# A change to a kernel

A Trainium2 kernel in raw Bass for eight cores. Each change is traced through the code before it is run; then its result is given, and at the end why.

## The inputs

From the reference program:

~~~python
kernel_name = 'mk_seq_preln_d1_jaxref_1024_656095'
def setup_inputs(seed: int = 0):
    np.random.seed(seed)
    _w = jnp.asarray
    def _L0_attn_setup():
        import jax, jax.numpy as jnp
        import numpy as np
        B, S, D = (4, 2048, 1024)
        KD, VD = (1024, 1024)
        key = jax.random.key(seed)
        ks = jax.random.split(key, 9)
        sc_in = 1.0 / np.sqrt(D)
        sc_v = 1.0 / np.sqrt(VD)
        return {'x': jax.random.normal(ks[0], (B, S, D), dtype=jnp.float32), 'Wq': jax.random.normal(ks[1], (KD, D), dtype=jnp.float32) * sc_in, 'bq': jax.random.normal(ks[2], (KD,), dtype=jnp.float32) * 0.01, 'Wk': jax.random.normal(ks[3], (KD, D), dtype=jnp.float32) * sc_in, 'bk': jax.random.normal(ks[4], (KD,), dtype=jnp.float32) * 0.01, 'Wv': jax.random.normal(ks[5], (VD, D), dtype=jnp.float32) * sc_in, 'bv': jax.random.normal(ks[6], (VD,), dtype=jnp.float32) * 0.01, 'Wo': jax.random.normal(ks[7], (D, VD), dtype=jnp.float32) * sc_v, 'bo': jax.random.normal(ks[8], (D,), dtype=jnp.float32) * 0.01}
    _L0_attn_in = _L0_attn_setup()
    def _L0_ffn_setup():
        import jax, jax.numpy as jnp
        import numpy as np
        DIM = 1024
        def _reference_tuple_inner(x, W_r, W_k, W_v, mu_r, mu_k):
            B, T, C = x.shape
            x_prev = jnp.concatenate([jnp.zeros((B, 1, C), x.dtype), x[:, :-1, :]], axis=1)
            xr = mu_r * x + (1.0 - mu_r) * x_prev
            xk = mu_k * x + (1.0 - mu_k) * x_prev
            r = jax.nn.sigmoid(jnp.einsum('btc,dc->btd', xr, W_r))
            k = jnp.einsum('btc,dc->btd', xk, W_k)
            k_act = jnp.square(jax.nn.relu(k))
            out = r * jnp.einsum('btc,dc->btd', k_act, W_v)
            new_state = x[:, -1, :]
            return (out, new_state)
        key = jax.random.key(seed)
        ks = jax.random.split(key, 6)
        B, T, C = (8, 2048, DIM)
        x = jax.random.normal(ks[0], (B, T, C), dtype=jnp.float32)
        s = 1.0 / np.sqrt(C)
        W_r = jax.random.uniform(ks[1], (C, C), jnp.float32, -s, s)
        W_k = jax.random.uniform(ks[2], (C, C), jnp.float32, -s, s)
        W_v = jax.random.uniform(ks[3], (C, C), jnp.float32, -s, s)
        mu_r = jax.random.uniform(ks[4], (C,), jnp.float32)
        mu_k = jax.random.uniform(ks[5], (C,), jnp.float32)
        return {'x': x, 'W_r': W_r, 'W_k': W_k, 'W_v': W_v, 'mu_r': mu_r, 'mu_k': mu_k}
    _L0_ffn_in = _L0_ffn_setup()
    _d = {
        "L0_attn_x": _L0_attn_in["x"],
        "L0_attn_Wq": _L0_attn_in["Wq"],
        "L0_attn_bq": _L0_attn_in["bq"],
        "L0_attn_Wk": _L0_attn_in["Wk"],
        "L0_attn_bk": _L0_attn_in["bk"],
        "L0_attn_Wv": _L0_attn_in["Wv"],
        "L0_attn_bv": _L0_attn_in["bv"],
        "L0_attn_Wo": _L0_attn_in["Wo"],
        "L0_attn_bo": _L0_attn_in["bo"],
        "L0_ffn_W_r": _L0_ffn_in["W_r"],
        "L0_ffn_W_k": _L0_ffn_in["W_k"],
        "L0_ffn_W_v": _L0_ffn_in["W_v"],
        "L0_ffn_mu_r": _L0_ffn_in["mu_r"],
        "L0_ffn_mu_k": _L0_ffn_in["mu_k"],
    }
    _x0 = _d["L0_attn_x"]
    _d["L0_attn_x"] = jax.random.normal(jax.random.fold_in(jax.random.key(seed), 1), (8, 4096, 1024), dtype=_x0.dtype)
    del _x0
    return _d
~~~

## The kernel

This version passes the check below. Parts that the changes do not touch are left out, as marked.

~~~python
import numpy as np
import ml_dtypes
import concourse.bass as bass
import concourse.mybir as mybir
from concourse.bass_utils import run_bass_kernel_spmd
F32 = mybir.dt.float32
BF16 = mybir.dt.bfloat16
AF = mybir.ActivationFunctionType
OP = mybir.AluOpType
D = 1024
NCH = 8
KB = 1024
def build_core(S):
    nc = bass.Bass("TRN2", target_bir_lowering=False)
    assert S % 512 == 0 and S >= 1024
    NU = S // 512
    NBLK = S // 128
# ... lines 18 to 40 left out
    def bank(i):
        return ps.ap()[:, (i % 8) * 512:(i % 8 + 1) * 512]
# ... lines 43 to 49 stand in the diff
        return bank((5, 6, 7, 1, 2, 3, 4, 0)[g % 8])
# ... lines 51 to 54 left out
    c_idf = const("c_idf", [128, 128])
# ... lines 56 to 76 left out
    s_al = const("s_al", [128, 8])
    s_lp = const("s_lp", [128, 8])
    s_li = const("s_li", [128, 4])
# ... lines 80 to 82 left out
    def at(name, kb, shape, dtype=F32):
        per = int(np.prod(shape[1:])) * mybir.dt.size(dtype)
        off = base + int(kb * KB)
        assert off + per <= top, (name, off + per - top)
        return nc.alloc_sbuf_tensor_at(name, shape, dtype, offset=off)
    a_hi = at("a_hi", 0, [128, 8192], BF16)
    a_lo = at("a_lo", 16, [128, 8192], BF16)
    w_hi = [at("wq_hi", 32, [128, 8192], BF16), at("wk_hi", 64, [128, 8192], BF16),
            at("wv_hi", 96, [128, 8192], BF16), at("wo_hi", 128, [128, 8192], BF16)]
    w_lo = [at("wq_lo", 48, [128, 8192], BF16), at("wk_lo", 80, [128, 8192], BF16),
            at("wv_lo", 112, [128, 8192], BF16), at("wo_lo", 144, [128, 8192], BF16)]
    stg = [at(f"stg{i}", 160 + 4 * i, [128, 1024]) for i in range(4)]
    stq = [at(f"stq{i}", 96 + 4 * i, [128, 1024]) for i in range(16)]
# ... lines 96 to 120 left out
    V = [at("V0", 64, [128, 8192], BF16), at("V1", 48, [128, 8192], BF16)]
# ... lines 122 to 130 stand in the diff
           for w, kbs in (("wk2_", (0, 16)), ("wr_", (64, 80)),
# ... lines 132 to 135 left out
    xrf = at("xrf", 55, [128, 512])
# ... lines 137 to 143 left out
    xr = at("xr", 176, [128, 8192], BF16)
    sem = nc.alloc_semaphore
    c_ld = sem("c_ld")
# ... lines 147 to 154 stand in the diff
    pe_g = sem("pe_g")
    hi_g = sem("hi_g")
    ps_free = sem("ps_free")
# ... lines 158 to 172 left out
    pe_qk = sem("pe_qk")
# ... lines 174 to 182 stand in the diff
    gp_x1 = sem("gp_x1")
    x1_st = [sem(f"x1_st{i}") for i in range(4)]
# ... lines 185 to 194 left out
    ac_kh = sem("ac_kh")
# ... lines 196 to 201 stand in the diff
    dv_k2 = sem("dv_k2")
# ... lines 203 to 211 left out
    def g_m(i):
        if i < 4:
            return 16 + i
        if i < 8:
            return 21 + i
        return 29 + 2 * (i - 8)
# ... lines 218 to 223 left out
    def g_v(u, i):
        return g_u(u) + (16 if u + 1 < NU else 8) + i
    G_ALL = g_v(NU - 1, 7) + 1
    def hi_of(g):
        return g + 1 if g < 20 else g - 4
    chunks = []
# ... lines 230 to 233 left out
    NCK = len(chunks)
    items = []
# ... lines 236 to 238 left out
    NI = len(items)
    def first_chunk(g):
        return g * (g + 1) // 2
    def opens(i):
        return i // 4 == first_chunk(items[i][0])
    load_j, load_buf, load_nth, load_after, load_of = [], [], [], [], []
# ... lines 245 to 257 left out
    def loads(n):
        return 2 <= n < NCK and load_of[n] >= 2 and \
            load_of[n] not in load_of[:n]
    epi = [i for i, it in enumerate(items) if it[0] == it[1]]
    epi_no = {i: n for n, i in enumerate(epi)}
# ... lines 263 to 267 left out
    def load_t(e, g, q):
        e.wait_ge(st_t, 16 * (g + 1))
        if g >= 2:
            e.wait_ge(pe_qk, group_end(g - 2))
        cols = slice(q * 2048, (q + 1) * 2048)
        if g == 1:
            half = (t_1h, t_1l)[q // 2]
            out = half.ap()[:, (q % 2) * 2048:(q % 2 + 1) * 2048]
        else:
            out = (t_ev, t_od)[g % 2].ap()[:, cols]
        e.dma_start(out=out, in_=td.ap()[g][:, cols]).then_inc(t_ld[g % 2], 16)
    def load_k(e, m, q):
        j, b = load_j[m], load_buf[m]
        e.wait_ge(st_k[j % 2], 16 * (j // 2 + 1))
        if m >= 2:
            e.wait_ge(pe_qk, chunk_end(load_after[m]))
        cols = slice(q * 2048, (q + 1) * 2048)
        e.dma_start(out=K[b].ap()[:, cols], in_=kd.ap()[j][:, cols]
                    ).then_inc(k_ld[b], 16)
    def load_v(e, m, q):
        j, b = load_j[m], load_buf[m]
        e.wait_ge(st_v[0], 32 * (j + 1))
        e.wait_ge(st_v[1], 32 * (j + 1))
        if m >= 2:
            e.wait_ge(pe_pv, chunk_end(load_after[m]))
        e.dma_start(out=V[b].ap()[:, q * 2048:(q + 1) * 2048],
                    in_=vd.ap()[4 * j + q]).then_inc(v_ld[b], 16)
# ... lines 295 to 300 left out
    def w24(t, k, c0, n):
        return t.ap()[:, k * 1024 + c0:k * 1024 + c0 + n]
    def hl(t, k, off, c0, n):
        return t.ap()[:, k * 512 + off + c0:k * 512 + off + c0 + n]
# ... lines 305 to 310 left out
    def sync_prog(e):
        for p in range(16):
            e.dma_start(out=stq[p].ap(), in_=rows(W_NAMES[p % 2], p // 2)
                        ).then_inc(q_ld[p], 16)
        for dst, src in ((c_idb, idbd), (c_onb, onbd), (c_idf, idfd),
# ... lines 316 to 318 left out
        for p in range(16, 32):
# ... lines 320 to 326 stand in the diff
        def load_x(u):
            if u >= 2:
                e.wait_ge(pe_g, g_x(u - 2, 7) + 1)
# ... lines 330 to 332 left out
        e.wait_ge(pe_g, 16)
        load_x(0)
        load_x(1)
        def store_k(u):
# ... lines 337 to 352 stand in the diff
            if u == NU - 1:
                for q in range(4):
                    load_t(e, 0, q)
                e.wait_ge(pe_g, g_v(NU - 2, 7) + 1)
# ... lines 357 to 364 left out
                for q in range(4):
                    load_t(e, 1, q)
            e.wait_ge(ps_free, g_t(u, 7) + 1)
            e.dma_start(out=td.ap()[u], in_=tS.ap()).then_inc(st_t, 16)
            if u + 1 < NU:
                store_k(u + 1)
# ... lines 371 to 389 stand in the diff
            e.dma_start(out=f_w[2][h].ap(),
                        in_=wcd.ap()[2][:, h * 8192:(h + 1) * 8192]
# ... lines 392 to 399 stand in the diff
                if t == NBLK - 1:
# ... lines 401 to 408 left out
        for h in range(2):
            e.wait_ge(dv_y, h + 1)
            cols = slice(h * 512, (h + 1) * 512)
            e.dma_start(out=yr3[NBLK - 1][:, cols],
                        in_=x1r[(NBLK - 1) % 2].ap()[:, cols]
                        ).then_inc(y_st[(NBLK - 1) % 2], 16)
# ... lines 415 to 424 stand in the diff
                        ).then_inc(xin_ld0 if u == 0 else xin_ld, 16)
# ... lines 426 to 430 left out
    def tensor_prog(e):
# ... lines 432 to 438 stand in the diff
                         w24(w_hi[1], k, h * 512, 512), start=(k == 0),
                         stop=False)
                e.matmul(bank(g), w24(w_hi[0], k, m * 128, 128),
                         w24(w_lo[1], k, h * 512, 512), start=False,
                         stop=False)
                mm = e.matmul(bank(g), w24(w_lo[0], k, m * 128, 128),
                              w24(w_hi[1], k, h * 512, 512), start=False,
# ... lines 446 to 454 stand in the diff
                         w24(rl, k, h * 512, 512), start=False, stop=False)
                mm = e.matmul(bank(g), w24(ll, k, m * 128, 128),
                              w24(rh, k, h * 512, 512), start=False,
                              stop=(k == NCH - 1))
            mm.then_inc(pe_g, 1)
        for g in range(8, 16):
            product(g, w_hi[0], w_lo[0], w_hi[1], w_lo[1], g // 2, g % 2)
        def transposes(u, c):
            g = g_x(u, c)
            e.wait_ge(ln_y, u + 1)
            e.wait_ge(ps_free, g - 7)
            for b in range(4):
                mm = e.transpose(bank(g)[:, b * 128:(b + 1) * 128],
                                 xa[u % 2].ap()[:, b * 1024 + c * 128:
# ... lines 469 to 480 stand in the diff
                    g = 20 + n
                    sh, sl = ((u_h, u_l), (bp_h, bp_l))[n // 2]
                    cols = slice((n % 2) * 512, (n % 2 + 1) * 512)
                    e.wait_ge(ps_free, g - 7)
                    e.matmul(bank(g), c_onb.ap(), sh.ap()[:, cols],
                             start=True, stop=False)
                    e.matmul(bank(g), c_onb.ap(), sl.ap()[:, cols],
                             start=False, stop=True).then_inc(pe_g, 1)
                e.wait_ge(ps_free, 17)
# ... lines 490 to 498 left out
                e.matmul(o, c_onb.ap(), s_ccl.ap()[:, 0:1], start=False,
                         stop=True).then_inc(pe_g, 1)
            if i >= 8:
                transposes(0, i - 8)
        def scores(i):
            g, j, s, n = items[i]
# ... lines 505 to 514 stand in the diff
                c = s * 1024 + k * 128
                if g == 1:
                    th, tl = t_1h.ap()[:, c:c + 128], t_1l.ap()[:, c:c + 128]
                else:
                    t = (t_ev, t_od)[g % 2].ap()
                    th, tl = t[:, c:c + 128], t[:, 4096 + c:4096 + c + 128]
                e.matmul(out, th, hl(kk, k, 0, 0, n), start=(k == 0),
                         stop=False)
                e.matmul(out, th, hl(kk, k, 4096, 0, n), start=False,
                         stop=False)
# ... lines 525 to 530 stand in the diff
                g = g_t(u, mo)
                e.wait_ge(ps_free, g - 7)
                for k in range(NCH):
                    if mo == 0:
                        e.wait_ge(ps_free, g_x(u, k) + 1)
# ... lines 536 to 539 left out
                    mm = e.matmul(bank(g), w24(a_lo, k, mo * 128, 128),
                                  hl(y, k, 0, 0, 512), start=False,
                                  stop=(k == NCH - 1))
                mm.then_inc(pe_g, 1)
                if u + 1 < NU:
                    transposes(u + 1, mo)
            for i in range(8):
                b, h = i // 2, i % 2
                g = g_v(u, i)
                e.wait_ge(ps_free, g - 7)
                for k in range(NCH):
# ... lines 551 to 553 left out
                    e.matmul(bank(g), hl(y, k, 0, b * 128, 128),
                             w24(m_lo, k, h * 512, 512), start=False,
                             stop=False)
                    mm = e.matmul(bank(g), hl(y, k, 4096, b * 128, 128),
# ... lines 558 to 577 stand in the diff
                    vh = fw(v, kb, 0, h * 512, 512)
                    vl = fw(v, kb, 1024, h * 512, 512)
                    e.matmul(o, ph, vh, start=(kb == 0), stop=False)
                    e.matmul(o, ph, vl, start=False, stop=False)
                    mm = e.matmul(o, pl, vh, start=False, stop=last)
            mm.then_inc(pe_pv, 1)
        def bank_ready(g):
# ... lines 585 to 587 left out
            if p == 7:
# ... lines 589 to 595 stand in the diff
                return
# ... lines 597 to 607 left out
        def transposes2(u, c):
            g = c_x(u, c)
            if c == 0 or u > 0:
                e.wait_ge(f_y, u + 1)
# ... lines 612 to 618 stand in the diff
                mm = e.transpose(bank_f(g)[:, b * 128:(b + 1) * 128],
                                 xin[b].ap()[:, c * 128:(c + 1) * 128],
                                 c_idf.ap())
            mm.then_inc(pe_x2, 1)
        def keys(u, mo, k):
# ... lines 624 to 627 left out
            e.matmul(o, wh, hl(xk, k, 0, 0, 512), start=(k == 0), stop=False)
            e.matmul(o, wh, hl(xk, k, 4096, 0, 512), start=False, stop=False)
            mm = e.matmul(o, wl, hl(xk, k, 0, 0, 512), start=False,
# ... lines 631 to 644 stand in the diff
                for k in range(NCH):
# ... lines 646 to 664 left out
            def by_token(g, x, w, i, done):
                b, h = i // 2, i % 2
                for k in range(NCH):
# ... lines 668 to 673 left out
                    mm = e.matmul(bank_f(g), tl, wh, start=False,
                                  stop=(k == NCH - 1))
                mm.then_inc(done, 1)
# ... lines 677 to 683 stand in the diff
            if u == 0:
# ... lines 685 to 692 left out
    def vector_prog(e):
        def pair(kk):
            p = 2 * kk
            k = kk % 8
            t = 0 if kk < 8 else 2
# ... lines 698 to 703 stand in the diff
            e.wait_ge(w_h, p + 1)
            e.tensor_tensor(w24(w_lo[t], k, 0, 1024), s0.ap(),
# ... lines 706 to 712 stand in the diff
                e.wait_ge(c_b, 48)
            if kk < 8:
# ... lines 715 to 735 left out
            e.drain()
        def split(acc, h, l):
            e.tensor_copy(h, acc)
            e.drain()
            e.tensor_tensor(l, acc, h, op=OP.subtract).then_inc(w_spl, 1)
        def lo_of(g, out, hi):
            e.wait_ge(hi_g, hi_of(g))
            e.tensor_tensor(out, bank(g), hi, op=OP.subtract
                            ).then_inc(ps_free, 1)
# ... lines 745 to 750 stand in the diff
        split(acc_u.ap(), u_h.ap(), u_l.ap())
# ... lines 752 to 755 left out
        e.drain()
        e.tensor_copy(s_cch.ap()[:, 0:1], s_cc.ap())
        e.drain()
# ... lines 759 to 782 left out
        def ln_aggr(u):
            e.drain()
# ... lines 785 to 788 left out
        def ln_norm(u, b):
            if b == 0:
                e.wait_ge(ln_sq, u + 1)
                e.reciprocal(s_rinv.ap(), s_rst.ap())
                e.drain()
            y = xa[u % 2].ap()[:, b * 1024:(b + 1) * 1024]
            mm = e.tensor_scalar(y, y, s_mv.ap()[:, b * 2:b * 2 + 1],
                                 s_rinv.ap()[:, b:b + 1], op0=OP.subtract,
                                 op1=OP.mult)
            if b == 3:
                mm.then_inc(ln_y, 1)
            e.drain()
# ... lines 801 to 803 left out
            e.drain()
# ... lines 805 to 811 left out
        for h in range(2):
            e.wait_ge(pe_g, 21 + h)
            e.tensor_scalar(u_bc.ap()[:, h * 512:(h + 1) * 512], bank(20 + h),
                            1.0 / 32, None, op0=OP.mult).then_inc(ps_free, 1)
        for h in range(2):
            e.wait_ge(pe_g, 23 + h)
            e.tensor_tensor(c_bp.ap()[:, h * 512:(h + 1) * 512], bank(22 + h),
                            bob.ap()[:, h * 512:(h + 1) * 512], op=OP.add
                            ).then_inc(ps_free, 1)
        e.wait_ge(pe_g, 25)
        e.tensor_scalar(c_c0.ap(), bank(24)[:, 8:9], 1.0 / 32, None,
                        op0=OP.mult)
        e.tensor_copy(c_ce.ap(), bank(24)[:, 0:8]).then_inc(ps_free, 1)
# ... lines 825 to 833 left out
        for i in range(8, 16):
# ... lines 835 to 840 left out
            if NU > 1 and i in (14, 15):
# ... lines 842 to 847 stand in the diff
            e.wait_ge(ac_abs, i + 1)
            if j == g:
                e.tensor_tensor(a[:, n - 128:n], a[:, n - 128:n], c_mask.ap(),
                                op=OP.add)
                e.drain()
            if opens(i):
                phase[s] = 0
                start = 0.0
            else:
                start = s_nm.ap()[:, 2 * s + phase[s]:2 * s + phase[s] + 1]
                phase[s] = 1 - phase[s]
            if i >= 2:
                e.wait_ge(ac_p, i - 1)
            new = s_nm.ap()[:, 2 * s + phase[s]:2 * s + phase[s] + 1]
            e.tensor_scalar(js.ap()[:, 0:n], a[:, 0:n], -1.0, start,
                            op0=OP.mult, op1=OP.min, accum_out=new
                            ).then_inc(dv_st, 1)
        def accumulate(i):
            g, j, s, n = items[i]
            q = i % 2
            al = s_al.ap()[:, i % 8:i % 8 + 1]
            lp = s_lp.ap()[:, i % 8:i % 8 + 1]
            l = s_l.ap()[:, s:s + 1]
            o = o_sb.ap()[:, s * 1024:(s + 1) * 1024]
            prod = bank_pair(1 + 2 * q)
            e.wait_ge(ac_p, i + 1)
            if not opens(i):
                e.scalar_tensor_tensor(l, l, al, lp, op0=OP.mult, op1=OP.add)
            else:
                e.tensor_copy(l, lp)
            if j == g:
                e.drain()
                e.reciprocal(s_li.ap()[:, s:s + 1], l)
            e.wait_ge(pe_pv, i + 1)
            if opens(i) and g > 0:
                e.wait_ge(x1_st[s], 16 * g)
            if opens(i):
                e.tensor_copy(o, prod).then_inc(dv_o, 1)
            else:
                e.scalar_tensor_tensor(o, o, al, prod, op0=OP.mult,
                                       op1=OP.add).then_inc(dv_o, 1)
            if j == g and i < NI - 4:
                finished(i)
        def finished(i):
            s = items[i][2]
            t = epi_no[i]
            o = o_sb.ap()[:, s * 1024:(s + 1) * 1024]
            e.drain()
            e.wait_ge(xb_ld[t % 4], 16 * (t // 4 + 1))
            e.scalar_tensor_tensor(o, o, s_li.ap()[:, s:s + 1],
                                   xb[t % 4].ap(), op0=OP.mult, op1=OP.add
                                   ).then_inc(dv_x1, 1)
        for u in range(NU):
            for mo in range(NCH):
                g = g_t(u, mo)
                e.wait_ge(hi_g, hi_of(g))
                e.scalar_tensor_tensor(
                    tile4(tS, 4096 + mo * 128), bank4(g),
                    c_ce.ap()[:, mo:mo + 1], tile4(tS, mo * 128),
                    op0=OP.add, op1=OP.subtract).then_inc(ps_free, 1)
# ... lines 908 to 913 left out
            for b in range(4):
                for h in range(2):
                    lo_of(g_v(u, 2 * b + h),
# ... lines 917 to 928 stand in the diff
            e.tensor_copy(y2T.ap()[:, 0:1], s_car.ap()[:, c:c + 1])
            e.wait_ge(pe_x2, n + 1)
            e.tensor_copy(y2T.ap()[:, 1:513], bank_f(c_x(u, c))
                          ).then_inc(dv_x2, 1)
            e.drain()
            e.tensor_copy(s_car.ap()[:, c:c + 1], y2T.ap()[:, 512:513])
            e.tensor_tensor(dif.ap(), y2T.ap()[:, 1:513], y2T.ap()[:, 0:512],
                            op=OP.subtract)
            e.drain()
            if n >= 1:
                e.wait_ge(gp_kl, n)
# ... lines 940 to 975 stand in the diff
            if u + 1 < NU:
                ln2_norm(e, u + 1)
            for i in range(8):
# ... lines 979 to 985 left out
                if u == NU - 1 and i >= 6:
# ... lines 987 to 989 left out
                    e.drain()
                    e.wait_ge(x1r_ld[t % 2], 16 * (t // 2 + 1))
                    e.tensor_tensor(xs, xs, rs, op=OP.add).then_inc(dv_y, 1)
    def ln2_stats(e, wait=True):
# ... lines 994 to 999 left out
        e.drain()
# ... lines 1001 to 1003 left out
    def ln2_norm(e, u):
        e.wait_ge(f_sq, u + 1)
        e.reciprocal(s_rinv.ap(), s_rst.ap())
        e.drain()
        for b in range(4):
            mm = e.tensor_scalar(xin[b].ap(), xin[b].ap(),
# ... lines 1010 to 1012 left out
        mm.then_inc(f_y, 1)
    def tile4(t, off):
        return bass.AP(t, off, [[8192, 128], [1024, 4], [1, 128]])
    def bank4(g):
        return bank(g).rearrange("p (b n) -> p b n", b=4)
# ... lines 1018 to 1023 stand in the diff
                e.wait_ge(q_ld[p], 16)
            else:
# ... lines 1026 to 1032 stand in the diff
            e.wait_ge(pe_g, g + 1)
            e.copy(out, bank(g)).then_inc(hi_g, 1)
# ... lines 1035 to 1045 left out
        def sqrt_ln(u):
# ... lines 1047 to 1049 left out
            e.activation(s_rst.ap(), bass.AP(s_mv, 1, [[8, 128], [2, 4]]),
                         AF.Sqrt, bias=c_eps.ap()).then_inc(ln_sq, 1)
        def m_out(i):
            hi_out(g_m(i), w24(m_hi, i // 2, (i % 2) * 512, 512))
        def x_out(u, c):
            if c == 0 and u == 0:
                e.wait_ge(ps_free, 25)
# ... lines 1057 to 1065 left out
        for i in range(8, 16):
            m_out(i)
            x_out(0, i - 8)
# ... lines 1069 to 1074 stand in the diff
            a = a_sb[q].ap()[:, 0:n]
            e.wait_ge(pe_qk, i + 1)
# ... lines 1077 to 1087 stand in the diff
                phase[s] = 0
            else:
                phase[s] = 1 - phase[s]
            new = s_nm.ap()[:, 2 * s + phase[s]:2 * s + phase[s] + 1]
            old = s_nm.ap()[:, 2 * s + 1 - phase[s]:2 * s + 2 - phase[s]]
            if not opens(i):
                e.activation(s_al.ap()[:, i % 8:i % 8 + 1], old, AF.Exp,
                             scale=-1.0, bias=new)
# ... lines 1096 to 1103 stand in the diff
                if mo == 0 and u > 0:
                    e.wait_ge(st_t, 16 * u)
                if mo == 0 and u == 0:
                    e.wait_ge(ps_free, 25)
                e.wait_ge(pe_g, g + 1)
                e.activation(tile4(tS, mo * 128), bank4(g), AF.Identity,
                             bias=c_ce.ap()[:, mo:mo + 1]).then_inc(hi_g, 1)
# ... lines 1111 to 1114 left out
            for i in range(8):
                b, h = i // 2, i % 2
# ... lines 1117 to 1149 stand in the diff
            e.copy(hl(xk, c, 0, 0, 512), xkf.ap()).then_inc(ac_kh, 1)
            e.wait_ge(dv_mr, n + 1)
# ... lines 1152 to 1159 stand in the diff
                t = tsq[mo % 2].ap()
# ... lines 1161 to 1168 left out
            if u + 1 < NU:
# ... lines 1170 to 1175 stand in the diff
                             bank_f(c_u(u) + 8 + i), AF.Sigmoid
# ... lines 1177 to 1180 left out
    def sqrt_ln2(e, u):
        e.wait_ge(f_mv, 4 * (u + 1))
        if u > 0:
            e.wait_ge(f_y, u)
# ... lines 1185 to 1197 stand in the diff
            if n >= 2:
# ... lines 1199 to 1223 left out
        def finish(t):
            s = epi_blk[t] % 4
            o = o_sb.ap()[:, s * 1024:(s + 1) * 1024]
            e.wait_ge(dv_x1, t + 1)
            e.tensor_tensor(o, o, c_bp.ap(), op=OP.add).then_inc(gp_x1, 1)
            e.wait_ge(gp_x1, t + 1)
            e.dma_start(out=x1d.ap()[epi_blk[t]], in_=o
                        ).then_inc(x1_st[s], 16)
            if t + 4 < NBLK:
# ... lines 1233 to 1244 stand in the diff
                for t in (2, 3):
                    e.dma_start(out=xb[t].ap(), in_=xr3[epi_blk[t]]
                                ).then_inc(xb_ld[t], 16)
            if i - 3 in epi_no and i < NI - 1:
# ... lines 1249 to 1256 left out
            if i == NI - 13:
                load_xin(e, 0)
        def mix_lo(u, c):
            n = 8 * u + c
            e.wait_ge(ac_kh, n + 1)
# ... lines 1262 to 1281 stand in the diff
                if t == NBLK - 1:
# ... lines 1283 to 1354 left out
~~~

## The check

Each version is built for the chip and then run in the instruction-level simulator with its race detector on. The run must end, and the outputs must be finite and agree with the reference within bounds. A version can fail by a data race, a semaphore race, a deadlock, NaN or inf, wrong values, a read of memory that it has not written, or a refusal by the build. The simulator fills memory that was never written with NaN and refuses most reads of bytes that still belong to an earlier tile. The race detector takes semaphore waits and drains, with what follows from them, as order. Queue order serves between TensorE's matmuls and transposes, except in the row-tile case below; on another engine it does not order a compute instruction's write after an earlier compute instruction's read, whatever the distance. It also counts as data races, when nothing orders them, two engines on one PSUM bank and 32-partition quadrant, reads included; two matmuls from different row tiles of one tiling mode into one bank and quadrant; and two Pool instructions in which different Q7 cores both read or both write the same 16 partitions, the cores being counted from each operand's start partition. A wait on an engine's compute instruction covers its earlier compute instructions. Most reads of SBUF or PSUM bytes last written under another tensor's name are refused, padding included.

## Change 1, to the kernel above

~~~diff
--- before.py
+++ after.py
@@ -43,7 +43,9 @@
     def bank_pair(i):
         return ps.ap()[:, i * 512:(i + 2) * 512]
     def bank_s(i):
-        return bank((6, 7, 0, 5)[i % 4])
+        return bank(6 + i % 2)
+    def bank_t(i):
+        return bank((0, 5)[i % 2])
     def bank_o(i, h):
         return bank(1 + 2 * (i % 2) + h)
     def bank_f(g):
@@ -122,9 +124,8 @@
     o_sb = at("o_sb", 96, [128, 4096])
     a_sb = [at(f"a_sb{i}", 112 + 2 * i, [128, 512]) for i in range(2)]
     p_sb = [at(f"p_sb{i}", 116 + 2 * i, [128, 512]) for i in range(2)]
-    phl = [at(f"phl{i}", 120 + 2 * i, [128, 1024], BF16) for i in range(3)]
+    pT = [at(f"pT{i}", 120 + 2 * i, [128, 1024], BF16) for i in range(2)]
     js = at("js", 126, [128, 512])
-    pT = [at(f"pT{i}", 136 + 2 * i, [128, 1024], BF16) for i in range(4)]
     xb = [at(f"xb{i}", kb, [128, 1024])
           for i, kb in enumerate((144, 148, 128, 132))]
     f_w = [[at(f"{w}{i}", kb, [128, 8192], BF16) for i, kb in enumerate(kbs)]
@@ -147,8 +148,10 @@
     c_b = sem("c_b")
     q_ld = [sem(f"q_ld{i}") for i in range(16)]
     w_ld = [sem(f"w_ld{i}") for i in range(4)]
+    w_wm = sem("w_wm")
     w_h = sem("w_h")
     w_lv = sem("w_lv")
+    w_lk = sem("w_lk")
     w_lg = sem("w_lg")
     w_acc = sem("w_acc")
     w_spl = sem("w_spl")
@@ -174,9 +177,9 @@
     ac_abs = sem("ac_abs")
     dv_st = sem("dv_st")
     ac_p = sem("ac_p")
+    pe_t = sem("pe_t")
     ac_hi = sem("ac_hi")
-    gp_lo = sem("gp_lo")
-    t_dn = [sem(f"t_dn{i}") for i in range(4)]
+    dv_pt = sem("dv_pt")
     pe_pv = sem("pe_pv")
     dv_o = sem("dv_o")
     dv_x1 = sem("dv_x1")
@@ -196,6 +199,7 @@
     ac_rh = sem("ac_rh")
     gp_kl = sem("gp_kl")
     gp_rl = sem("gp_rl")
+    dv_rl = sem("dv_rl")
     pe_k = sem("pe_k")
     ac_relu = sem("ac_relu")
     ac_sq = sem("ac_sq")
@@ -320,7 +324,7 @@
             if p >= 20:
                 e.wait_ge(w_h, p - 3)
                 e.wait_ge(w_acc, (p - 4) // 2 + 1)
-                e.wait_ge(w_lg, (p - 4) // 2 + (p - 4) % 2)
+                e.wait_ge(w_lg, (p - 4) // 2 + (p - 4) % 2 - 8)
             e.dma_start(out=stg[p % 4].ap(),
                         in_=rows(W_NAMES[2 + p % 2], p // 2 - 8)
                         ).then_inc(w_ld[p % 4], 16)
@@ -337,16 +341,6 @@
             e.wait_ge(ps_free, g_x(u, 7) + 1)
             e.dma_start(out=kd.ap()[u], in_=yT[u % 2].ap()
                         ).then_inc(st_k[u % 2], 16)
-        def weights_t(i):
-            n = items[i][3]
-            e.wait_ge(ac_hi, i + 1)
-            e.wait_ge(gp_lo, i + 1)
-            if i >= 4:
-                e.wait_ge(pe_pv, i - 3)
-            e.dma_start_transpose(
-                out=pT[i % 4].ap()[:, 0:2 * n].rearrange("p (b q) -> p b q",
-                                                         q=128),
-                in_=phl[i % 3].ap()[:, 0:2 * n]).then_inc(t_dn[i % 4], 16)
         store_k(0)
         load_x(2) if NU > 2 else None
         for u in range(NU):
@@ -371,19 +365,29 @@
                 if u + 3 < NU:
                     load_x(u + 3)
             for b in range(4):
-                if u == NU - 1 and b >= 2:
-                    for i in ((0,), (1, 2))[b - 2]:
-                        weights_t(i)
                 e.wait_ge(ps_free, g_v(u, 2 * b + 1) + 1)
                 e.dma_start(out=vd.ap()[4 * u + b], in_=vS[b % 2].ap()
                             ).then_inc(st_v[b % 2], 16)
-        for i in range(3, NI):
-            weights_t(i)
+        e.wait_ge(pe_g, G_ALL)
+        for q in range(4):
+            load_v(e, 1, q)
+        for ck in range(NCK):
+            g = chunks[ck][0]
+            if loads(ck + 1):
+                for q in range(4):
+                    load_k(e, load_of[ck + 1], q)
+            if g + 1 < NU and 2 <= ck and ck - first_chunk(g) < 2:
+                load_t(e, g + 1, 2 * (ck - first_chunk(g)))
+                load_t(e, g + 1, 2 * (ck - first_chunk(g)) + 1)
+            if loads(ck + 1):
+                for q in range(4):
+                    load_v(e, load_of[ck + 1], q)
         e.wait_ge(pe_pv, NI)
         for h in range(2):
             e.dma_start(out=f_w[1][h].ap(),
                         in_=wcd.ap()[1][:, h * 8192:(h + 1) * 8192]
                         ).then_inc(fw_ld[1], 16)
+        load_xin(e, 1)
         for i in range(4):
             e.wait_ge(x1_st[i], 16 * NU)
         for h in range(2):
@@ -392,8 +396,6 @@
                         ).then_inc(fw_ld[2], 16)
         load_x1r(e, 0)
         load_x1r(e, 1)
-        if NU > 1:
-            load_xin(e, 1)
         for u in range(NU):
             for b in range(4):
                 t = 4 * u + b
@@ -415,10 +417,9 @@
         e.wait_ge(y_st[0], 16 * (NBLK // 2))
         e.wait_ge(y_st[1], 16 * (NBLK // 2) + 16)
     def load_xin(e, u):
-        if u == 0:
-            for i in range(4):
-                e.wait_ge(x1_st[i], 16)
-        else:
+        for i in range(4):
+            e.wait_ge(x1_st[i], 16 * (u + 1))
+        if u > 0:
             e.wait_ge(pe_x2, 8 * u)
         for b in range(4):
             e.dma_start(out=xin[b].ap(), in_=x1d.ap()[4 * u + b]
@@ -432,7 +433,7 @@
         for k in range(NCH):
             e.wait_ge(w_h, 2 * k + 2)
             e.wait_ge(w_lv, k + 1)
-            e.wait_ge(w_lg, k + 1)
+            e.wait_ge(w_lk, k + 1)
             for g in range(8):
                 m, h = g // 2, g % 2
                 e.matmul(bank(g), w24(w_hi[0], k, m * 128, 128),
@@ -446,9 +447,11 @@
                               stop=(k == NCH - 1))
                 if k == NCH - 1:
                     mm.then_inc(pe_g, 1)
-        def product(g, lh, ll, rh, rl, m, h):
+        def product(g, lh, ll, rh, rl, m, h, ready=None):
             e.wait_ge(ps_free, g - 7)
             for k in range(NCH):
+                if ready:
+                    ready(k)
                 e.matmul(bank(g), w24(lh, k, m * 128, 128),
                          w24(rh, k, h * 512, 512), start=(k == 0), stop=False)
                 e.matmul(bank(g), w24(lh, k, m * 128, 128),
@@ -469,12 +472,14 @@
                                                 b * 1024 + (c + 1) * 128],
                                  c_idf.ap())
             mm.then_inc(pe_g, 1)
-        e.wait_ge(w_h, 32)
-        e.wait_ge(w_lv, 16)
-        e.wait_ge(w_lg, 16)
+        def piece_in(k):
+            e.wait_ge(w_h, 18 + 2 * k)
+            e.wait_ge(w_lv, 9 + k)
+            e.wait_ge(w_lg, 1 + k)
         e.wait_ge(c_ld, 16 * 8)
         for i in range(16):
-            product(g_m(i), w_hi[2], w_lo[2], w_hi[3], w_lo[3], i // 2, i % 2)
+            product(g_m(i), w_hi[2], w_lo[2], w_hi[3], w_lo[3], i // 2, i % 2,
+                    piece_in if i == 0 else None)
             if i == 3:
                 e.wait_ge(w_spl, 3)
                 for n in range(4):
@@ -505,10 +510,10 @@
             m = load_of[i // 4]
             e.wait_ge(t_ld[g % 2], 64 * (g // 2 + 1))
             e.wait_ge(k_ld[load_buf[m]], 64 * load_nth[m])
-            if i < 4:
-                e.wait_ge(ps_free, g_v(NU - 1, (1, 2, 3, 0)[i]) + 1)
-            else:
-                e.wait_ge(ac_abs, i - 3)
+            if i < 2:
+                e.wait_ge(ps_free, g_v(NU - 1, 1 + i) + 1)
+            else:
+                e.wait_ge(ac_abs, i - 1)
             out = bank_s(i)[:, 0:n]
             kk = K[load_buf[m]]
             for k in range(NCH):
@@ -525,6 +530,19 @@
                 mm = e.matmul(out, tl, hl(kk, k, 0, 0, n), start=False,
                               stop=(k == NCH - 1))
             mm.then_inc(pe_qk, 1)
+        def weights_t(i):
+            n = items[i][3]
+            e.wait_ge(ac_p, i + 1)
+            if i < 2:
+                e.wait_ge(ps_free, g_v(NU - 1, (3, 0)[i]) + 1)
+            else:
+                e.wait_ge(dv_pt, i - 1)
+            o = bank_t(i)
+            for kb in range(n // 128):
+                mm = e.transpose(o[:, kb * 128:(kb + 1) * 128],
+                                 p_sb[i % 2].ap()[:, kb * 128:(kb + 1) * 128],
+                                 c_idf.ap())
+            mm.then_inc(pe_t, 1)
         for u in range(NU):
             y = yT[u % 2]
             for mo in range(NCH):
@@ -558,20 +576,22 @@
                                   w24(m_hi, k, h * 512, 512), start=False,
                                   stop=(k == NCH - 1))
                 mm.then_inc(pe_g, 1)
-                if u == NU - 1 and i >= 4:
-                    scores(i - 4)
+                if u == NU - 1 and i in (5, 6):
+                    scores(i - 5)
+                    if i == 6:
+                        weights_t(0)
         e.wait_ge(ps_free, G_ALL)
         def values(i):
             n = items[i][3]
             m = load_of[i // 4]
-            e.wait_ge(t_dn[i % 4], 16 * (i // 4 + 1))
+            e.wait_ge(dv_pt, i + 1)
             e.wait_ge(v_ld[load_buf[m]], 64 * load_nth[m])
             if i >= 2:
                 e.wait_ge(dv_o, i - 1)
-            v, w = V[load_buf[m]], pT[i % 4]
+            v, w = V[load_buf[m]], pT[i % 2]
             for kb in range(n // 128):
                 ph = w.ap()[:, kb * 128:(kb + 1) * 128]
-                pl = w.ap()[:, n + kb * 128:n + (kb + 1) * 128]
+                pl = w.ap()[:, 512 + kb * 128:512 + (kb + 1) * 128]
                 last = kb == n // 128 - 1
                 for h in range(2):
                     o = bank_o(i, h)
@@ -589,7 +609,9 @@
                 e.wait_ge(dv_x2, 8)
                 return
             if p < 8:
-                if p < 3:
+                if p < 1:
+                    e.wait_ge(dv_pt, NI)
+                elif p < 3:
                     e.wait_ge(ac_abs, NI)
                 else:
                     e.wait_ge(dv_o, NI - 1 if p < 5 else NI)
@@ -612,7 +634,7 @@
             if u > 0:
                 bank_ready(g)
             elif c == 0:
-                e.wait_ge(ac_abs, NI - 1)
+                e.wait_ge(dv_pt, NI - 1)
             else:
                 e.wait_ge(dv_x2, c)
             for b in range(4):
@@ -631,14 +653,13 @@
                           stop=(k == NCH - 1))
             if k == NCH - 1:
                 mm.then_inc(pe_k, 1)
-        for i in range(3, NI + 3):
-            if 4 <= i < NI:
+        for i in range(2, NI + 2):
+            if i < NI:
                 scores(i)
-            if i == NI:
-                transposes2(0, 0)
-            if i == NI + 1:
-                transposes2(0, 1)
-            values(i - 3)
+            if i <= NI:
+                weights_t(i - 1)
+            transposes2(0, i - NI) if i >= NI else None
+            values(i - 2)
         for u in range(NU):
             if u == 0:
                 e.wait_ge(fw_ld[0], 16 * NCH)
@@ -677,7 +698,10 @@
             if u == 0:
                 e.wait_ge(fw_ld[1], 32)
             e.wait_ge(ac_rh, 8 * (u + 1))
-            e.wait_ge(gp_rl, 8 * (u + 1))
+            if u == 0:
+                e.wait_ge(dv_rl, 8)
+            else:
+                e.wait_ge(gp_rl, 8 * u)
             for i in range(8):
                 bank_ready(c_u(u) + 8 + i)
                 by_token(c_u(u) + 8 + i, xr, f_w[1], i, pe_r)
@@ -698,6 +722,7 @@
             if kk < 8:
                 s0, s1 = stq[p], stq[p + 1]
                 e.wait_ge(q_ld[p], 16)
+                e.wait_ge(q_ld[p + 1], 16)
             else:
                 s0, s1 = stg[p % 4], stg[(p + 1) % 4]
                 e.wait_ge(w_ld[p % 4], 16 * (p // 4 - 3))
@@ -706,7 +731,10 @@
                             w24(w_hi[t], k, 0, 1024), op=OP.subtract
                             ).then_inc(w_lv, 1)
             if kk < 8:
-                e.wait_ge(q_ld[p + 1], 16)
+                e.wait_ge(w_h, p + 2)
+                e.tensor_tensor(w24(w_lo[1], k, 0, 1024), s1.ap(),
+                                w24(w_hi[1], k, 0, 1024), op=OP.subtract
+                                ).then_inc(w_lk, 1)
             else:
                 e.wait_ge(w_ld[(p + 1) % 4], 16 * (p // 4 - 3))
             if kk == 0:
@@ -745,6 +773,7 @@
         def a_evict(g):
             m, h = g // 2, g % 2
             lo_of(g, w24(a_lo, m, h * 512, 512), w24(a_hi, m, h * 512, 512))
+        e.memset(s_li.ap(), 1.0).then_inc(w_wm, 1)
         for kk in range(8):
             pair(kk)
         a_evict(0)
@@ -842,6 +871,12 @@
                 ln_norm(1, 2 * (i - 14))
                 ln_norm(1, 2 * (i - 14) + 1)
         phase = [0] * 4
+        def weights_out(i):
+            n = items[i][3]
+            e.wait_ge(ac_hi, i + 1)
+            e.tensor_tensor(pT[i % 2].ap()[:, 512:512 + n],
+                            bank_t(i)[:, 0:n], pT[i % 2].ap()[:, 0:n],
+                            op=OP.subtract).then_inc(dv_pt, 1)
         def maximum(i):
             g, j, s, n = items[i]
             a = a_sb[i % 2].ap()
@@ -917,12 +952,21 @@
                           vS[b % 2].ap()[:, 1024 + h * 512:
                                          1024 + (h + 1) * 512],
                           vS[b % 2].ap()[:, h * 512:(h + 1) * 512])
-                    if u == NU - 1 and b >= 2:
-                        if b == 2 and h == 0:
+                    i = 2 * b + h
+                    if u == NU - 1 and i in (5, 6):
+                        if i == 5:
                             e.wait_ge(st_t, 16 * NU)
-                        maximum(2 * (b - 2) + h)
+                        maximum(i - 5)
+                        if i == 6:
+                            weights_out(0)
                 if u + 2 < NU:
                     ln_norm(u + 2, b)
+        def first_rl(c):
+            e.wait_ge(ac_rh, c + 1)
+            e.tensor_tensor(hl(xr, c, 4096, 0, 512), xrf.ap(),
+                            hl(xr, c, 0, 0, 512), op=OP.subtract
+                            ).then_inc(dv_rl, 1)
+            e.drain()
         def mix(u, c):
             n = 8 * u + c
             e.drain()
@@ -940,36 +984,37 @@
             e.scalar_tensor_tensor(xkf.ap(), dif.ap(), c_muk.ap()[:, c:c + 1],
                                    y2T.ap()[:, 0:512], op0=OP.mult, op1=OP.add
                                    ).then_inc(dv_mk, 1)
-            if n >= 1:
-                e.wait_ge(gp_rl, n)
+            if n >= 9:
+                e.wait_ge(gp_rl, n - 8)
+            elif 1 <= n < 8:
+                first_rl(n - 1)
             e.scalar_tensor_tensor(xrf.ap(), dif.ap(), c_mur.ap()[:, c:c + 1],
                                    y2T.ap()[:, 0:512], op0=OP.mult, op1=OP.add
                                    ).then_inc(dv_mr, 1)
         e.memset(s_car.ap(), 0.0)
         e.wait_ge(st_k[(NU - 1) % 2], 16 * ((NU - 1) // 2 + 1))
-        for i in range(3, NI + 3):
-            if 4 <= i < NI:
+        for i in range(2, NI + 2):
+            if i < NI:
                 maximum(i)
-            if i == NI:
-                mix(0, 0)
-            if i == NI + 1:
-                mix(0, 1)
-            accumulate(i - 3)
+            if i <= NI:
+                weights_out(i - 1)
+            if i >= NI:
+                mix(0, i - NI)
+            accumulate(i - 2)
             if i == NI - 8:
                 ln2_stats(e)
             if i == NI - 6:
                 ln2_norm(e, 0)
         for c in range(2, NCH):
             mix(0, c)
-            if c < 6:
-                finished(NI - 6 + c)
+        first_rl(7)
         for u in range(NU):
             for mo in range(NCH):
                 e.wait_ge(ac_sq, 8 * u + mo + 1)
-                if u == 0 and mo == 0:
-                    e.wait_ge(gp_x1, NBLK)
                 e.tensor_copy(hl(k2, mo, 0, 0, 512), tsq[mo % 2].ap()
                               ).then_inc(dv_k2, 1)
+                if u == 0 and mo >= 4:
+                    finished(NI - 8 + mo)
                 if u + 1 < NU and mo == 3:
                     e.wait_ge(xin_ld, 64 * (u + 1))
                     ln2_stats(e, wait=False)
@@ -1018,6 +1063,8 @@
     def scalar_prog(e):
         for dst, src in ((c_bk, bkf), (c_bq, bqf), (c_bv, bvf)):
             e.dma_start(out=dst.ap(), in_=src.ap()).then_inc(c_b, 16)
+        e.wait_ge(w_wm, 1)
+        e.copy(s_al.ap()[:, 0:4], s_li.ap())
         def piece(p):
             kk, side = p // 2, p % 2
             if p < 16:
@@ -1026,7 +1073,6 @@
                 e.wait_ge(w_ld[p % 4], 16 * (p // 4 - 3))
             if p == 16:
                 e.wait_ge(w_acc, 8)
-                e.wait_ge(w_lg, 8)
             e.copy(w24(w_hi[2 * (kk // 8) + side], kk % 8, 0, 1024),
                    (stq[p] if p < 16 else stg[p % 4]).ap()).then_inc(w_h, 1)
         def hi_out(g, out):
@@ -1069,6 +1115,13 @@
             if NU > 1 and i == 13:
                 sqrt_ln(1)
         phase = [0] * 4
+        def weights_hi(i):
+            n = items[i][3]
+            e.wait_ge(pe_t, i + 1)
+            if i >= 2:
+                e.wait_ge(pe_pv, i - 1)
+            e.copy(pT[i % 2].ap()[:, 0:n], bank_t(i)[:, 0:n]
+                   ).then_inc(ac_hi, 1)
         def weights(i):
             g, j, s, n = items[i]
             q = i % 2
@@ -1077,11 +1130,11 @@
             blk = 4 * g + s
             e.activation(a, bank_s(i)[:, 0:n], AF.Abs, scale=1.0 / 32,
                          bias=s_r.ap()[:, blk:blk + 1]).then_inc(ac_abs, 1)
+            if i >= 1:
+                weights_hi(i - 1)
             e.wait_ge(dv_st, i + 1)
             if i >= 2:
-                e.wait_ge(gp_lo, i - 1)
-            if i >= 3:
-                e.wait_ge(t_dn[(i - 3) % 4], 16 * ((i - 3) // 4 + 1))
+                e.wait_ge(pe_t, i - 1)
             if i >= 8:
                 e.wait_ge(dv_o, i - 7)
             if opens(i):
@@ -1096,8 +1149,6 @@
             e.activation(p_sb[q].ap()[:, 0:n], a, AF.Exp, bias=new,
                          accum_out=s_lp.ap()[:, i % 8:i % 8 + 1]
                          ).then_inc(ac_p, 1)
-            e.activation(phl[i % 3].ap()[:, 0:n], a, AF.Exp, bias=new
-                         ).then_inc(ac_hi, 1)
         for u in range(NU):
             for mo in range(NCH):
                 g = g_t(u, mo)
@@ -1117,33 +1168,15 @@
                 if h == 0 and 4 * u + b >= 2:
                     e.wait_ge(st_v[b % 2], 16 * ((4 * u + b) // 2))
                 hi_out(g_v(u, i), vS[b % 2].ap()[:, h * 512:(h + 1) * 512])
-                if u == NU - 1 and i >= 4:
-                    if i == 4:
+                if u == NU - 1 and i in (5, 6):
+                    if i == 5:
                         e.wait_ge(st_t, 16 * NU)
-                    weights(i - 4)
-                if u == NU - 1 and i == 7:
-                    for q in range(4):
-                        load_v(e, 1, q)
-        for i in range(4, NI):
+                    weights(i - 5)
+        for i in range(2, NI):
             weights(i)
-            ck, r = i // 4, i % 4
-            g = chunks[ck][0]
-            if loads(ck + 1):
-                m = load_of[ck + 1]
-                if r < 2:
-                    load_k(e, m, 2 * r)
-                    load_k(e, m, 2 * r + 1)
-                if r == 3:
-                    load_v(e, m, 0)
-                    load_v(e, m, 1)
-            if r == 0 and loads(ck):
-                load_v(e, load_of[ck], 2)
-                load_v(e, load_of[ck], 3)
-            if r == 2 and g + 1 < NU and ck - first_chunk(g) < 2:
-                load_t(e, g + 1, 2 * (ck - first_chunk(g)))
-                load_t(e, g + 1, 2 * (ck - first_chunk(g)) + 1)
             if i == NI - 7:
                 sqrt_ln2(e, 0)
+        weights_hi(NI - 1)
         def mix_hi(u, c):
             n = 8 * u + c
             e.wait_ge(dv_mk, n + 1)
@@ -1152,8 +1185,6 @@
             e.copy(hl(xr, c, 0, 0, 512), xrf.ap()).then_inc(ac_rh, 1)
         for c in range(NCH):
             mix_hi(0, c)
-        for i in range(4):
-            e.wait_ge(x1_st[i], 16 * NU)
         for u in range(NU):
             for mo in range(NCH):
                 n = 8 * u + mo
@@ -1170,6 +1201,8 @@
                 sqrt_ln2(e, u + 1)
             if u > 0:
                 e.wait_ge(gp_y, 8 * u)
+            else:
+                e.wait_ge(dv_x1, NBLK)
             for i in range(8):
                 e.wait_ge(pe_r, 8 * u + i + 1)
                 e.activation(r_sb.ap()[:, i * 512:(i + 1) * 512],
@@ -1185,13 +1218,11 @@
         e.activation(s_rst.ap(), bass.AP(s_mv, 1, [[8, 128], [2, 4]]),
                      AF.Sqrt, bias=c_eps.ap()).then_inc(f_sq, 1)
     def gpsimd_prog(e):
-        for kk in range(16):
+        for kk in range(8, 16):
             p = 2 * kk + 1
-            t = 1 if kk < 8 else 3
             e.wait_ge(w_h, p + 1)
-            e.tensor_tensor(w24(w_lo[t], kk % 8, 0, 1024),
-                            (stq[p] if kk < 8 else stg[p % 4]).ap(),
-                            w24(w_hi[t], kk % 8, 0, 1024), op=OP.subtract
+            e.tensor_tensor(w24(w_lo[3], kk % 8, 0, 1024), stg[p % 4].ap(),
+                            w24(w_hi[3], kk % 8, 0, 1024), op=OP.subtract
                             ).then_inc(w_lg, 1)
         e.wait_ge(pe_g, g_u(0))
         def load_w(n):
@@ -1233,12 +1264,7 @@
                 e.dma_start(out=xb[t % 4].ap(), in_=xr3[epi_blk[t + 4]]
                             ).then_inc(xb_ld[t % 4], 16)
         for i in range(NI):
-            n = items[i][3]
-            q = i % 2
-            e.wait_ge(ac_hi, i + 1)
-            e.tensor_tensor(phl[i % 3].ap()[:, n:2 * n], p_sb[q].ap()[:, 0:n],
-                            phl[i % 3].ap()[:, 0:n], op=OP.subtract
-                            ).then_inc(gp_lo, 1)
+            e.wait_ge(ac_p, i + 1)
             if i == 2:
                 e.wait_ge(st_v[0], 32 * NU)
                 e.wait_ge(st_v[1], 32 * NU)
@@ -1262,20 +1288,22 @@
             e.tensor_tensor(hl(xk, c, 4096, 0, 512), xkf.ap(),
                             hl(xk, c, 0, 0, 512), op=OP.subtract
                             ).then_inc(gp_kl, 1)
+            if u == 0:
+                return
             e.wait_ge(ac_rh, n + 1)
             e.tensor_tensor(hl(xr, c, 4096, 0, 512), xrf.ap(),
                             hl(xr, c, 0, 0, 512), op=OP.subtract
                             ).then_inc(gp_rl, 1)
         for c in range(NCH):
             mix_lo(0, c)
-            if 2 <= c < 6:
-                finish(epi_no[NI - 6 + c])
         for u in range(NU):
             for mo in range(NCH):
                 e.wait_ge(dv_k2, 8 * u + mo + 1)
                 e.tensor_tensor(hl(k2, mo, 4096, 0, 512), tsq[mo % 2].ap(),
                                 hl(k2, mo, 0, 0, 512), op=OP.subtract
                                 ).then_inc(gp_k2, 1)
+                if u == 0 and mo >= 4:
+                    finish(epi_no[NI - 8 + mo])
             for i in range(8):
                 t = 4 * u + i // 2
                 h = i % 2
~~~

### Trace

1. The hunks, in order.
 - `bank_s` becomes banks 6 and 7, and new `bank_t` is banks 0 and 5.
 - `phl` goes, and `pT` becomes two tiles at 120 and 122 KiB.
 - New semaphores are `w_wm`, `w_lk`, `pe_t`, `dv_pt` and `dv_rl`. `gp_lo` and `t_dn` go.
 - Sync: the `w_lg` count is shifted by 8, the DMA transposes go, all K, t and V loads of the attention loop arrive, and `load_xin` moves and waits on `x1_st`.
 - Tensor: `w_lk`, per-piece `piece_in`, PE transposes `weights_t`, and a pipeline one item shorter.
 - Vector: the odd low halves of the first 8 pairs, `weights_out`, `first_rl`, later `finished`, and a memset of `s_li`.
 - Scalar: a warm-up copy, `weights_hi`, no K, V or t loads, and a `dv_x1` wait.
 - Pool: fewer subtracts and later `finish`.

2. Weight pieces. For kk < 8 the vector engine waits `w_h, p + 2` and writes `w_lo[1]`; the PE waits `w_lk, k + 1`. At k = 0 that is `w_h` 2, `w_lv` 1, `w_lk` 1. Does dropping `w_lg, 8` before scalar piece 16 expose the `stq` bytes? `w_acc, 8` stands, and vector increments it in each pair after that pair's subtractions, so it covers them. For p = 21 the sync wait is 8 + 1 - 8 = 1, the Pool's kk = 8 subtraction, which reads `stg[1]`. At k = 7 `piece_in` waits `w_h` 32, `w_lv` 16, `w_lg` 8, matching 8 Pool pairs.

3. Warm-up. `s_li` is filled by `e.memset(s_li.ap(), 1.0).then_inc(w_wm, 1)`, and scalar waits `w_wm, 1` before copying it to `s_al`. Nothing unwritten is read.

4. PSUM during the last V products. The old waits tied g_v indices 1, 2, 3, 0 to banks 6, 7, 0, 5. The new scores 0 and 1 wait on indices 1 and 2 (banks 6, 7), and `weights_t` 0 and 1 wait on 3 and 0 (banks 0, 5). `bank_o` uses 1 to 4 after `ps_free, G_ALL`. The banks agree.

5. The item pipeline, at i = 10. `scores(10)` waits `ac_abs` 9, so bank 6 has been read for item 8. `weights_t(9)` waits `ac_p` 10 and `dv_pt` 8, so item 7's bank 5 is free. `weights_hi(9)` waits `pe_t` 10 and `pe_pv` 8, so the values of item 7 have finished with `pT[1]`. `weights_out(9)` waits `ac_hi` 10, which keeps scalar and vector apart on bank 5. Exp 10 into `p_sb[0]` waits `pe_t` 9, past item 8's transposes. Could abs 10 overwrite `a_sb[0]` under exp 8? Scalar waited `dv_st` 10 in item 9, and `maximum(9)` waited for abs 9, which comes after exp 8; the order holds.

6. Startup order. After V product 6 the PE issues `scores(1)` and `weights_t(0)`, waiting `ac_p` 1. Scalar reaches that in `weights(0)` after product 5, given `dv_st` 1 from `maximum(0)`. Then `weights(1)` runs abs 1, `weights_hi(0)` and the `dv_st` 2 wait; vector gives `maximum(1)` before `weights_out(0)`. No cycle here.

7. Moved loads. The old scalar loop ran `for i in range(4, NI)`, and at r = 2 did
`if r == 2 and g + 1 < NU and ck - first_chunk(g) < 2` with quarters `2 * (ck - first_chunk(g))` and the next. `first_chunk(g)` is g(g+1)/2: 0, 1, 3, 6. So ck = 1 (g = 1, offset 0) loaded t 2 quarters 0 and 1, and ck = 2 (offset 1) loaded quarters 2 and 3.
The new sync loop has `if g + 1 < NU and 2 <= ck and ck - first_chunk(g) < 2`. By hand:
 - ck = 0, g = 0: rejected; t 1 is loaded earlier by the printed `load_t(e, 1, q)`.
 - ck = 1, g = 1: rejected by `2 <= ck`.
 - ck = 2, g = 1: offset 1, so t 2 quarters 2 and 3.
 - ck = 3, 4, g = 2: t 3 quarters 0, 1 then 2, 3.
 - ck = 6, 7, g = 3: t 4.
So who loads quarters 0 and 1 of t 2?

8. Following that question. Loads in the left-out lines are unchanged. If one of them loaded t 2, the old kernel would have loaded those quarters twice. The printed old loads give exactly four for g = 2, and `scores` asks exactly `e.wait_ge(t_ld[g % 2], 64 * (g // 2 + 1))`: 128 for g = 2. `t_ld[0]` has 64 from t 0's four quarters. Two quarters of t 2 bring 32, total 96. S is 4096 by the input shape (8, 4096, 1024) on eight cores, so NU = 8 and group 2 exists.

9. Could a later load raise `t_ld[0]` past 128? The next even group is t 4, at ck = 6, and `load_t` first waits `pe_qk, group_end(2)`. The PE cannot finish group 2, as its first scores, item 12 (chunk 3), wait for 128. Odd groups feed `t_ld[1]`. Sync waits on the PE and the PE on sync, so the cycle is closed. Scalar then waits `pe_qk` 13, and vector and Pool wait behind it.

10. Remaining places. `transposes2(0, 0)` in bank 0 waits `dv_pt, NI - 1`; item NI - 2 is even and used bank 0, and bank 5 waits `dv_pt, NI`. `first_rl(c)` reads `xrf` before `mix(0, c + 1)` overwrites it, with a drain between; the last call makes `dv_rl` 8. For u ≥ 1 the `gp_rl` counts drop by 8 everywhere. Removing the vector's `gp_x1, NBLK` wait and scalar's `x1_st` waits depends on where `k2`, `tsq` and `r_sb` lie, in left-out lines; that stays open, but it comes after the attention loop.

11. Weighing. The bank and tile reuse of the new transposes is closed by waits. The guard `2 <= ck` drops one pair of loads on every schedule, and item 12 waits for a count that cannot be reached. The open overlap question lies behind this point. The forecast is a hang in group 2 of the attention loop.

Verdict before the run: it deadlocks (chance of passing: 5 in 100).

### Result

The version deadlocked.

~~~text
DeadlockException: Deadlock detected!
simulate(): machine quiescent with 5 timeline(s) still parked — deadlock:
  Core 0: PE waits for SP, SP waits for PE.
  Core 0: PE is stuck at I-6387 (EventSemaphore, just before kernel.py:526): t_ld0 (Sem148) is 96 and must be >= 128. SP I-462 (DMACopy, kernel.py:282) would add 16, but comes 35 instructions after I-427, where SP is stuck; 7 more instructions would add to it.
  Core 0: SP is stuck at I-427 (EventSemaphore, just before kernel.py:289): pe_qk (Sem158) is 12 and must be >= 16. PE I-6413 (Matmult, kernel.py:530) would add 1, but comes 26 instructions after I-6387, where PE is stuck; 131 more instructions would add to it.
  Core 0: ACT is stuck at I-23841 (EventSemaphore, just before kernel.py:1131): pe_qk (Sem158) is 12 and must be >= 13. PE I-6413 (Matmult, kernel.py:530) would add 1, but comes 26 instructions after I-6387, where PE is stuck; 131 more instructions would add to it.
  Core 0: DVE is stuck at I-20478 (EventSemaphore, just before kernel.py:897): ac_abs (Sem159) is 12 and must be >= 13. ACT I-23842 (Activation, kernel.py:1131) would add 1, but comes 1 instruction after I-23841, where ACT is stuck; 131 more instructions would add to it.
  Core 0: PL is stuck at I-26212 (EventSemaphore, just before kernel.py:1259): ac_p (Sem161) is 12 and must be >= 13. ACT I-23849 (Activation, kernel.py:1149) would add 1, but comes 8 instructions after I-23841, where ACT is stuck; 131 more instructions would add to it.
~~~

## Trying a fix

Steps 7 to 9 found this fault: `t_ld0` holds 96 instead of 128 because `2 <= ck` drops quarters 0 and 1 of t 2. One correction: SP is parked earlier than step 9 puts it, in `load_k`, wanting `pe_qk` 16. The repair must admit chunk 1 and still refuse chunk 0.

~~~diff
--- before.py
+++ after.py
@@ -377,5 +377,5 @@
                 for q in range(4):
                     load_k(e, load_of[ck + 1], q)
-            if g + 1 < NU and 2 <= ck and ck - first_chunk(g) < 2:
+            if g + 1 < NU and 1 <= ck and ck - first_chunk(g) < 2:
                 load_t(e, g + 1, 2 * (ck - first_chunk(g)))
                 load_t(e, g + 1, 2 * (ck - first_chunk(g)) + 1)
~~~

Chunk 1 adds 32, so `t_ld[0]` reaches 128 before item 12. These two loads wait for `st_t` 48 and `pe_qk` 4, both reached without t 2, and PE has then finished reading t 0. Chunk 0 stays refused, so t 1 is not loaded twice. K and V need no like repair, as `loads(ck + 1)` starts at chunk 2. The risk is the overlap of `k2`, `tsq` and `r_sb` in left-out lines, which the hang hid. Chance of passing: 82 in 100.

The patched version passed the check.

The pass confirms that admitting chunk 1 ends the deadlock, and that the overlaps the forecast feared, which rest on left-out lines, give no error in the check; the patched version was not run on a chip. It is a cure: the two missing quarters are now loaded, with only the waits that `load_t` itself makes and no part of the change given up. No other printed guard needs mending.

## Why change 1 failed

The deciding rule is the code's own semaphore arithmetic: `load_t` adds 16 for each quarter, and `scores` asks for all four quarters of every group on that semaphore. Before the change, scalar's loop `for i in range(4, NI)` began at chunk 1, so it needed no lower bound on `ck`. A chip would hang too (not run): the Trainium skill's page "Debugging Trainium Hangs" names an unsatisfiable set of semaphore waits as a cause.

The trace in hindsight. The forecast of the trace was right, and steps 7 and 8 decided it. Step 9 rightly finds that Sync and PE wait on each other, and the `load_t` with `group_end(2)` could not be reached in time; but it passes over the wait where SP stops first, in a `load_k`. That is likely the K load for chunk 5, issued at chunk 4, whose buffer wait is the end of chunk 3; this rests on left-out lines. Step 10 left open the removed `gp_x1` and `x1_st` waits. The first run did not reach them; the patched version, which differs only in the guard, settles them for the check.

To carry over. When loads move to another loop with a rewritten guard, list which quarters each trip issues and compare their total with the consumer's semaphore count for the first few groups.
